# A change to a kernel

A Trainium2 kernel in Tile for eight cores. Each change is traced through the code before it is run; then its result is given, and at the end why.

## The inputs

From the reference program:

~~~python
kernel_name = 'mk_seq_postln_d1_jaxref_r8_38e36b'
~~~

The reference program's inputs, by name, type and shape, before any split over the cores:

~~~text
L0_attn_x: bfloat16 [32, 256, 128]
L0_attn_in_proj_w: bfloat16 [512, 128]
L0_attn_in_proj_b: bfloat16 [512]
L0_attn_conv_w: bfloat16 [256, 1, 4]
L0_attn_conv_b: bfloat16 [256]
L0_attn_A_log: bfloat16 [256, 16]
L0_attn_B_param: bfloat16 [256, 16]
L0_attn_C_param: bfloat16 [256, 16]
L0_attn_log_dt: bfloat16 [256]
L0_attn_out_proj_w: bfloat16 [128, 256]
L0_attn_out_proj_b: bfloat16 [128]
L0_ffn_shared_w1: bfloat16 [256, 128]
L0_ffn_shared_w2: bfloat16 [128, 256]
L0_ffn_expert_w1: bfloat16 [8, 256, 128]
L0_ffn_expert_w2: bfloat16 [8, 128, 256]
L0_ffn_router_w: bfloat16 [8, 128]
L0_ffn_ln_gamma: bfloat16 [128]
L0_ffn_ln_beta: bfloat16 [128]
~~~

## The kernel

This version passes the check below. Parts that the changes do not touch are left out, as marked.

~~~python
import concourse.bass as bass
from concourse import mybir
from concourse.masks import make_identity
BF = mybir.dt.bfloat16
F32 = mybir.dt.float32
ALU = mybir.AluOpType
ACTF = mybir.ActivationFunctionType
AX = mybir.AxisListType.X
PSUM = bass.MemoryType.PSUM
SHARD = ("core_a", "core_b", "hbm")
EPS = 1e-5
def input_shard_spec():
    return {
        "L0_attn_x": (SHARD, None, None),
        "L0_attn_A_log": (SHARD, None),
        "L0_attn_B_param": (SHARD, None),
        "L0_attn_C_param": (SHARD, None),
        "L0_attn_log_dt": (SHARD,),
        "L0_ffn_expert_w1": (SHARD, None, None),
        "L0_ffn_expert_w2": (SHARD, None, None),
    }
def kernel(tc, ins, outs):
    nc = tc.nc
# ... lines 24 to 32 stand in the diff
def _body(tc, nc, ins, out, cp, wk, psz, psa, psm):
    A = {k.replace("L0_attn_", "").replace("L0_ffn_", ""): v for k, v in ins.items()}
    kscr = nc.dram_tensor("kscr", [32, 320], BF)
    def sb(shape, dt, name):
        return cp.tile(shape, dt, name=name)
    EWall = sb([128, 8, 4, 128], BF, "EWall")
    U = [sb([128, 1024], BF, f"U{c}") for c in range(2)]
    Yr = [sb([128, 4, 256], BF, f"Yr{i}") for i in range(2)]
    OUTg = [sb([128, 8, 2, 128], BF, f"OUTg{b}") for b in range(4)]
    kpar = sb([4, 4, 128], BF, "kpar")
    ldt = sb([4, 8], BF, "ldt")
    xs = sb([128, 4, 2, 128], BF, "xs")
    wx = sb([128, 2, 2, 128], BF, "wx")
    cw = sb([128, 2, 4], BF, "cw")
    cb = sb([128, 2], BF, "cb")
    ib = sb([128, 2], BF, "ib")
    ibr = sb([1, 256], BF, "ibr")
    gb = sb([128, 2], BF, "gb")
    wq = sb([128, 2, 4, 128], BF, "wq")
    opw = sb([128, 256], BF, "opw")
    rw = sb([8, 128], BF, "rw")
    bo = sb([128, 128], BF, "bo")
    ipw = A["in_proj_w"]
    warm = sb([128, 512], BF, "warm")
    ident = sb([128, 128], BF, "ident")
    tau = sb([128, 256], F32, "tau")
    xT = sb([128, 4, 259], BF, "xT")
    ones1 = sb([1, 1], BF, "ones1")
    kmask = sb([128, 4, 32], BF, "kmask")
    kpad = sb([32, 320], BF, "kpad")
    onesm = sb([128, 128], BF, "onesm")
# ... lines 64 to 97 stand in the diff
            nc.scalar.activation(hT[:, 256:512], ph[:, 2:4].rearrange("p t k -> p (t k)"), ACTF.Identity,
                                 bias=gbf[:, 1:2], scale=gbf[:, 0:1])
        else:
# ... lines 101 to 196 stand in the diff
        nc.scalar.dma_start(out=ldt[:], in_=A["log_dt"].rearrange("(g c) -> g c", g=4))
        make_identity(nc, ident[:])
        nc.sync.dma_start(out=kpar[:, 0, :], in_=A["A_log"].rearrange("(g c) n -> g (c n)", g=4))
        nc.scalar.dma_start(out=cw[:].rearrange("p c t -> p (c t)"),
                            in_=A["conv_w"].rearrange("(p c) o t -> p (c o t)", c=2))
        nc.gpsimd.iota(tau[:], [[1, 256]], base=0, channel_multiplier=0, allow_small_or_imprecise_dtypes=True)
        nc.gpsimd.memset(xT[:, :, 0:3], 0.0)
        cctx = tc.collective(replica_groups=[list(range(8))], sems=5,
                             shared_outs=[EWall[:], U[0][:], U[1][:], Yr[0][:], Yr[1][:]])
        with cctx as cc:
            nc.sync.dma_start(out=wx[:, 0].rearrange("p c k -> p (c k)"),
                              in_=ipw[0:256, :].rearrange("(p c) k -> p (c k)", c=2))
            nc.sync.dma_start(out=kpar[:, 1, :], in_=A["B_param"].rearrange("(g c) n -> g (c n)", g=4))
            nc.sync.dma_start(out=kpar[:, 2, :], in_=A["C_param"].rearrange("(g c) n -> g (c n)", g=4))
            nc.gpsimd.dma_start(out=ib[:], in_=A["in_proj_b"][0:256].rearrange("(p c) -> p c", c=2))
            nc.gpsimd.dma_start(out=cb[:], in_=A["conv_b"].rearrange("(p c) -> p c", c=2))
            diag = sb([128, 2, 4, 128], BF, "diag")
            for ct in range(2):
                nc.gpsimd.tensor_tensor(diag[:, ct], ident[:].unsqueeze(1).broadcast_to([128, 4, 128]),
                                        cw[:, ct, :].unsqueeze(2).broadcast_to([128, 4, 128]), ALU.mult)
            nc.gpsimd.memset(kmask[:], 1.0)
            nc.gpsimd.affine_select(out=kmask[:], in_=kmask[:], pattern=[[128, 4], [-16, 32]], base=0,
                                    channel_multiplier=1, compare_op=ALU.is_ge, fill=0.0)
            nc.gpsimd.affine_select(out=kmask[:], in_=kmask[:], pattern=[[-128, 4], [16, 32]], base=15,
                                    channel_multiplier=-1, compare_op=ALU.is_ge, fill=0.0)
            nc.gpsimd.dma_start(out=ibr[:], in_=A["in_proj_b"][256:512].rearrange("(o d) -> o d", o=1))
            nc.gpsimd.memset(ones1[:], 1.0)
            nc.gpsimd.memset(kpad[:, 0:64], 0.0)
            nc.gpsimd.memset(onesm[:], 1.0 / 128)
            nc.gpsimd.memset(mhalf[:], -0.5)
            opb = sb([128, 8, 4, 8], BF, "opb")
            ibp = sb([1, 8, 4, 8], BF, "ibp")
            nc.sync.dma_start(out=wx[:, 1], in_=ipw[256:512, :].rearrange("(c p) k -> p c k", c=2))
            for o, (n1, n2) in enumerate((("expert_w1", "expert_w2"), ("shared_w1", "shared_w2"))):
                w1 = A[n1]
                w2 = A[n2]
                if o == 0:
                    w1 = w1.rearrange("e f d -> (e f) d")
                    w2 = w2.rearrange("e f d -> (e f) d")
                nc.sync.dma_start(out=wq[:, o, 0:2, :], in_=w1.rearrange("(h p) d -> p h d", h=2))
                nc.sync.dma_start(out=wq[:, o, 2:4, :].rearrange("p h d -> p (h d)"), in_=w2[:, :])
                if o == 0:
# ... lines 239 to 245 stand in the diff
            warmup(5)
            nc.vector.tensor_copy(kpar[:, 3, :].rearrange("g (c n) -> g c n", n=16),
                                  ldt[:].unsqueeze(2).broadcast_to([4, 8, 16]))
            kp2 = psm.tile([128, 4, 4], BF, name="kp2", tag="m")
            for i in (0, 3):
                nc.tensor.transpose(kp2[:, i, :], kpar[:, i, :], ident[0:4, 0:4])
            rate = sb([128, 4], F32, "rate")
            edt = sb([128, 4], F32, "edt")
            wgt = sb([128, 4], F32, "wgt")
            kps = sb([128, 4, 4], F32, "kps")
            nc.vector.tensor_copy(kps[:, 0::3, :], kp2[:, 0::3, :])
            nc.vector.tensor_tensor(rate[:], kps[:, 0, :], kps[:, 3, :], ALU.add)
            nc.scalar.activation(edt[:], kps[:, 3, :], ACTF.Exp)
            nc.scalar.activation(rate[:], rate[:], ACTF.Exp)
            kE = sb([128, 4, 256], BF, "kE")
            for g in range(4):
                nc.scalar.activation(kE[:, g, :], tau[:], ACTF.Exp, scale=rate[:, g:g + 1])
            WT = sb([128, 2, 4, 128], BF, "WT")
            W2T = sb([128, 8, 4, 8], BF, "W2T")
            def wtap(ct):
                pw = psm.tile([128, 4, 128], F32, name="pw", tag="m")
                nc.tensor.matmul(pw[:], wx[:, 0, ct, :], diag[:, ct], start=True, stop=True)
                if ct == 0:
                    nc.vector.tensor_copy(WT[:, ct], pw[:])
                else:
                    nc.scalar.copy(WT[:, ct], pw[:])
            for bp in range(2):
                px = psz.tile([128, 2, 2, 128], BF, name="px", tag="z")
                for b in range(2):
                    for tt in range(2):
                        nc.tensor.transpose(px[:, b, tt, :], xs[:, 2 * bp + b, tt, :], ident[:])
                nc.vector.tensor_copy(xT[:, 2 * bp:2 * bp + 2, 3:259].rearrange("k b (p t) -> k b p t", t=2),
                                      px[:].rearrange("k b t p -> k b p t"))
            klhs = sb([128, 4, 32], BF, "klhs")
            kp3 = psm.tile([128, 2, 4], BF, name="kp3", tag="m")
            for i in (1, 2):
                nc.tensor.transpose(kp3[:, i - 1, :], kpar[:, i, :], ident[0:4, 0:4])
            nc.vector.tensor_tensor(wgt[:], edt[:], kp3[:, 0, :], ALU.mult)
            warmup(1)
            wtap(0)
            nc.vector.tensor_tensor(wgt[:], wgt[:], kp3[:, 1, :], ALU.mult)
            nc.vector.tensor_tensor(klhs[:], kmask[:], wgt[:].unsqueeze(2).broadcast_to([128, 4, 32]), ALU.mult)
            warmup(1)
            wtap(1)
            cwf = sb([128, 2, 4], F32, "cwf")
            bu = sb([128, 2], F32, "bu")
            pc = sb([128, 2, 3], F32, "pc")
            cws = sb([128, 2], F32, "cws")
            nc.vector.tensor_tensor(cwf[:], cw[:], ib[:].unsqueeze(2).broadcast_to([128, 2, 4]), ALU.mult)
            nc.vector.tensor_copy(pc[:, :, 2:3], cwf[:, :, 0:1])
            nc.vector.tensor_reduce(cws[:], cwf[:], AX, ALU.add)
            nc.vector.tensor_tensor(pc[:, :, 1:2], pc[:, :, 2:3], cwf[:, :, 1:2], ALU.add)
            nc.vector.tensor_tensor(bu[:], cws[:], cb[:], ALU.add)
            nc.vector.tensor_tensor(pc[:, :, 0:1], pc[:, :, 1:2], cwf[:, :, 2:3], ALU.add)
            sc = sb([128, 2, 3], F32, "sc")
            hs = sb([128, 2, 3], F32, "hs")
            nhs = sb([128, 2, 3], F32, "nhs")
            EW = sb([128, 2, 4, 128], BF, "EW")
            qa = [sb([128, 4, 128], BF, f"qa{o}") for o in range(2)]
            qb = [sb([128, 4, 128], BF, f"qb{o}") for o in range(2)]
            def quant1(o):
                nc.vector.tensor_reduce(sc[:, o, 0:2], wq[:, o, 0:2, :], AX, ALU.add, apply_absolute_value=True)
                nc.vector.tensor_reduce(sc[:, o, 2:3], wq[:, o, 2:4, :].rearrange("p h d -> p (h d)"), AX, ALU.add,
                                        apply_absolute_value=True)
            def quant2(o):
                nc.vector.tensor_scalar(sc[:, o, 0:2], sc[:, o, 0:2], 1.0 / 128, EPS, ALU.mult, ALU.max)
                nc.vector.tensor_scalar(sc[:, o, 2:3], sc[:, o, 2:3], 1.0 / 256, EPS, ALU.mult, ALU.max)
                nc.vector.tensor_scalar(hs[:, o], sc[:, o], 0.5, None, ALU.mult)
                nc.vector.tensor_scalar(nhs[:, o], sc[:, o], -0.5, None, ALU.mult)
            def quant3(o, j):
                lo, hi = ((0, 1), (1, 2), (2, 4))[j]
                nc.vector.tensor_scalar(qa[o][:, lo:hi, :], wq[:, o, lo:hi, :], hs[:, o, j:j + 1], sc[:, o, j:j + 1],
                                        ALU.is_gt, ALU.mult)
                nc.vector.tensor_scalar(qb[o][:, lo:hi, :], wq[:, o, lo:hi, :], nhs[:, o, j:j + 1], sc[:, o, j:j + 1],
                                        ALU.is_lt, ALU.mult)
            def quant4(o):
                nc.vector.tensor_tensor(qa[o][:], qa[o][:], qb[o][:], ALU.subtract)
            def quant_t(o):
                pe = psm.tile([128, 4, 128], BF, name="pe", tag="m")
                for j in range(4):
                    nc.tensor.transpose(pe[:, j, :], qa[o][:, j, :], ident[:])
                nc.vector.tensor_copy(EW[:, o], pe[:])
            u = [sb([128, 4, 256], BF, f"u{c}") for c in range(2)]
            T = [sb([128, 8, 256], BF, f"T{q}") for q in range(2)]
            def loadT(eng, q, h):
                eng.dma_start(out=T[q][64 * h:64 * h + 64], in_=bass.AP(kscr[:, :].tensor, 1 + (16 * h + 8 * q) * 320,
                                                                        [[1, 64], [320, 8], [1, 256]]))
            def upart(ct, bp):
                pu = psz.tile([128, 2, 256], F32, name="pu", tag="z")
# ... lines 335 to 337 left out
                nc.vector.tensor_tensor(pu[:, :, 0:3], pu[:, :, 0:3], pc[:, ct, :].unsqueeze(1).broadcast_to([128, 2, 3]),
                                        ALU.subtract)
                nc.scalar.activation(u[ct][:, bp * 2:bp * 2 + 2, ::-1], pu[:], ACTF.Silu, bias=bu[:, ct:ct + 1])
            def usend(ct):
                return cc.remote_dma_broadcast_einops(
                    U[ct][:], u[ct][:].rearrange("p b t -> p (b t)"),
                    remote_sem=cc.sems[ct], rearrange="R (S a) f -> S (R a) f", sizes={"a": 16})
            upart(0, 0)
            kps2 = psm.tile([32, 256], F32, name="kps2", tag="m")
# ... lines 347 to 354 left out
            quant3(0, 0)
            upart(1, 0)
            quant3(0, 1)
            quant3(0, 2)
            upart(1, 1)
            uinc.append(usend(1))
            nc.sync.dma_start(out=rw[:], in_=A["router_w"][:, :])
            nc.sync.dma_start(out=bo[:], in_=A["out_proj_b"].rearrange("(o d) -> o d", o=1).broadcast_to([128, 128]))
# ... lines 363 to 367 left out
            pw2 = psm.tile([128, 2, 128], BF, name="pw2", tag="m")
            for ct in range(2):
                nc.tensor.transpose(pw2[:, ct, :], wx[:, 1, ct, :], ident[:])
            nc.vector.tensor_copy(W2T[:].rearrange("k i j r -> k r i j"),
                                  pw2[:].rearrange("k c (r i j) -> k (c r) i j", r=4, i=8))
            nc.gpsimd.iota(vidx[:], [[0, 4], [-1, 8]], base=8, channel_multiplier=0, allow_small_or_imprecise_dtypes=True)
            ibp4 = sb([1, 8, 4, 32], BF, "ibp4")
            nc.vector.tensor_copy(ibp4[:], ibp[:].rearrange("o i j r -> o i (j r)").unsqueeze(2).broadcast_to([1, 8, 4, 32]))
            pb2 = psm.tile([128, 8], F32, name="pb2", tag="m")
            for i in range(8):
                nc.tensor.matmul(pb2[:, i:i + 1], ibp4[:, i].rearrange("o b q -> o (b q)"), ones1[:], start=True, stop=True)
            b2 = sb([128, 8], F32, "b2")
            nc.vector.tensor_copy(b2[:], pb2[:])
            quant4(0)
            quant_t(0)
            gate2 = [sb([128, 2, 2, 256], BF, f"gate2{i}") for i in range(2)]
            def gates(q, h):
                pg = psz.tile([128, 2, 256], F32, name="pg", tag="z")
                for ii in range(2):
                    i = 4 * h + 2 * q + ii
                    for b in range(4):
                        nc.tensor.matmul(pg[32 * b:32 * b + 32, ii, :], W2T[:, i].rearrange("k j r -> k (j r)"),
                                         xT[:, b, 3:259], start=True, stop=True, tile_position=(0, 32 * b))
                for ii in range(2):
                    i = 4 * h + 2 * q + ii
                    nc.scalar.activation(gate2[q][:, h, ii], pg[:, ii], ACTF.Silu, bias=b2[:, i:i + 1])
            opb4 = sb([128, 8, 4, 32], BF, "opb4")
            nc.vector.tensor_copy(opb4[:], opb[:].rearrange("o i j r -> o i (j r)").unsqueeze(2).broadcast_to([128, 8, 4, 32]))
            UT = [sb([128, 4, 8, 4, 8], BF, f"UT{c}") for c in range(2)]
            idh = ident[:].rearrange("p (r h a) -> p h r a", r=8, h=2)
            idm = sb([128, 2, 64], BF, "idm")
            nc.vector.tensor_copy(idm[:].rearrange("p h (r a) -> p h r a", r=8), idh)
            cen = sb([128, 128], BF, "cen")
            nc.vector.tensor_tensor(cen[:], ident[:], onesm[:], ALU.subtract)
            def utrans(ct, kk):
                pt = psz.tile([128, 2, 4, 64], F32, name="pt", tag="z")
                for k2 in range(2):
                    k = 2 * kk + k2
                    for b in range(4):
                        s0 = b * 256 + (3 - k) * 64
                        for h in range(2):
                            nc.tensor.matmul(pt[64 * h:64 * h + 64, k2, b, :], U[ct][:, s0:s0 + 64], idm[:, h],
                                             start=True, stop=True, tile_position=(0, 64 * h))
                dst = UT[ct][:, 2 * kk:2 * kk + 2].rearrange("s k a b r -> s k b r a")
                src = pt[:].rearrange("s k b (r a) -> s k b r a", r=8)
                for k2 in range(2):
                    if kk == 0 or ct == 0:
                        nc.vector.tensor_copy(dst[:, k2], src[:, k2])
                    else:
                        nc.scalar.copy(dst[:, k2], src[:, k2])
            opT = sb([128, 8, 128], BF, "opT")
            def opw_t(h):
                po = psm.tile([128, 4, 128], F32, name="po", tag="m")
                for i in range(4):
                    nc.tensor.matmul(po[:, i, :], opb4[:, 4 * h + i].rearrange("o b q -> o (b q)"), cen[:], start=True,
                                     stop=True)
                nc.scalar.copy(opT[:, 4 * h:4 * h + 4], po[:])
            gates(0, 0)
            gates(0, 1)
            cc.wait_inc(cc.sems[0], uinc[0], acquire=[U[0][:]])
            utrans(0, 0)
            utrans(0, 1)
            gates(1, 0)
            gates(1, 1)
            quant1(1)
            quant2(1)
            cc.wait_inc(cc.sems[1], uinc[1], acquire=[U[1][:]])
            utrans(1, 0)
            utrans(1, 1)
            opw_t(0)
            opw_t(1)
            po2 = psm.tile([128, 8], BF, name="po2", tag="m")
            nc.tensor.transpose(po2[:], rw[:], ident[0:8, 0:8])
            rwT = sb([128, 8], BF, "rwT")
            nc.vector.tensor_copy(rwT[:], po2[:])
            bom = sb([128, 1], F32, "bom")
            nc.vector.tensor_reduce(bom[:], bo[:], AX, ALU.add)
            nc.vector.tensor_scalar(bom[:], bom[:], 1.0 / 128, None, ALU.mult)
            bo4 = sb([128, 2, 128], BF, "bo4")
            nc.vector.tensor_scalar(bo4[:], bo[:].unsqueeze(1).broadcast_to([128, 2, 128]), bom[:, 0:1], None, ALU.subtract)
# ... lines 448 to 454 stand in the diff
                pY = [psz.tile([128, 2, 256], F32, name="pY", tag="z") for _ in range(2)]
                for ii in range(2):
                    for k in range(4):
                        for j in range(4):
                            for h in range(2):
                                ap = 2 * (2 * q + ii) + j // 2
                                nc.tensor.matmul(
                                    pY[h][32 * j:32 * j + 32, ii, 64 * k:256],
                                    UT[j % 2][64 * h:64 * h + 64, k, ap].rearrange("s b r -> s (b r)"),
                                    T[q][64 * h:64 * h + 64, 4 * ii + j, 0:256 - 64 * k],
                                    start=(k == 0), stop=(k == 3), tile_position=(64 * h, 32 * j))
                nc.vector.tensor_copy(Ys[q][:, 0], pY[0][:])
                nc.scalar.copy(Ys[q][:, 1], pY[1][:])
                yinc.append(cc.remote_dma_broadcast_einops(
                    Yr[q][:].rearrange("p i t -> p (i t)"), Ys[q][:].rearrange("p h i t -> p (h i t)"),
                    remote_sem=cc.sems[2 + q], rearrange="R (j b S) f -> S (b j R) f", sizes={"j": 4, "b": 4}))
# ... lines 471 to 482 stand in the diff
            for q in range(2):
                cc.wait_inc(cc.sems[2 + q], yinc[q], acquire=[Yr[q][:]])
                g = wk.tile([128, 4, 256], BF, name="g", tag="g")
                nc.vector.tensor_tensor(g[:], Yr[q][:], gate2[q][:].rearrange("p h i t -> p (h i) t"), ALU.mult)
                for h in range(2):
                    for ii in range(2):
                        for tt in range(2):
                            for b in range(4):
                                nc.tensor.matmul(prv[b][:, tt * 128:tt * 128 + 128], g[32 * b:32 * b + 32, 2 * h + ii, tt::2],
                                                 opT[32 * b:32 * b + 32, 4 * h + 2 * q + ii, :], start=False,
# ... lines 493 to 528 stand in the diff
                    nc.tensor.matmul(pz[:, f, :], W[:, f, :], rhs[:], start=True, stop=True)
                nc.scalar.activation(se[:], pz[:], ACTF.Silu)
            else:
                for f in range(2):
                    pz = psz.tile([128, N], F32, name="pz", tag="z")
                    nc.tensor.matmul(pz[:], W[:, f, :], rhs[:], start=True, stop=True)
                    nc.scalar.activation(se[:, f, :], pz[:], ACTF.Silu)
            st8[k, "se"] = se
        def w2(k):
# ... lines 538 to 581 stand in the diff
~~~

## The check

Each version is built for the chip and then run in the instruction-level simulator with its race detector on. The run must end, and the outputs must be finite and agree with the reference within bounds. A version can fail by a data race, a semaphore race, a deadlock, NaN or inf, wrong values, a read of memory that it has not written, or a refusal by the build. The simulator fills memory that was never written with NaN and refuses most reads of bytes that still belong to an earlier tile. Tile gives a tile its slot at its first write; tiles of one tag take their slots in the order in which the code first writes them, while other ready work may be reordered; a deadlock over slots is found when the kernel is built.

## Change 1, to the kernel above

~~~diff
--- before.py
+++ after.py
@@ -24,9 +24,10 @@
     with (
         tc.sbuf_pool(name="cst", bufs=1) as cp,
         tc.sbuf_pool(name="wk", bufs=2) as wk,
-        tc.tile_pool(name="psz", bufs=4, space=PSUM) as psz,
+        tc.tile_pool(name="psz", bufs=3, space=PSUM) as psz,
         tc.tile_pool(name="psa", bufs=2, space=PSUM) as psa,
         tc.tile_pool(name="psm", bufs=2, space=PSUM) as psm,
+        tc.manual_schedule(),
         nc.allow_non_contiguous_dma(reason="small parameter vectors, toeplitz reads"),
     ):
         _body(tc, nc, ins, outs[0], cp, wk, psz, psa, psm)
@@ -64,34 +65,46 @@
     mhalf = sb([128, 8], F32, "mhalf")
     vidx = sb([128, 4, 8], F32, "vidx")
     chunks = [(0, 2), (2, 1), (3, 1)]
-    hc = sb([128, 4, 2, 128], BF, "hc")
+    hc = sb([128, 8, 128], BF, "hc")
     C = [dict() for _ in chunks]
-    mv = [wk.tile([128, 2, 2], F32, name="mv", tag=f"mv{b}", bufs=1) for b in range(4)]
-    s = [wk.tile([128, 2], F32, name="s", tag=f"s{b}", bufs=1) for b in range(4)]
-    s1 = [wk.tile([128, 2], F32, name="s1", tag=f"s1{b}", bufs=1) for b in range(4)]
+    halves = [dict(), dict()]
+    for hd in halves:
+        for nm in ("mv", "va", "ve", "s", "s1"):
+            hd[nm] = sb([128, 4, 2] if nm == "mv" else [128, 4], F32, f"{nm}{id(hd) == id(halves[1])}")
     def stats(b):
+        hd = halves[b // 2]
         st = wk.tile([128, 2, 6], F32, name="st", tag="st")
-        va = wk.tile([128, 2], F32, name="va", tag="va")
         for t in range(2):
-            nc.vector.bn_stats(st[:, t, :], hc[:, b, t, :])
+            nc.vector.bn_stats(st[:, t, :], hc[:, 2 * b + t, :])
         for t in range(2):
-            nc.vector.bn_aggr(mv[b][:, t, :], st[:, t, :])
-        nc.vector.tensor_scalar(va[:], mv[b][:, :, 1], 1.0 + EPS, EPS * EPS, ALU.mult, ALU.add)
-        nc.gpsimd.tensor_tensor(s[b][:], va[:], mhalf[:, 0:2], ALU.pow)
-    def ln1(c):
+            nc.vector.bn_aggr(hd["mv"][:, 2 * (b % 2) + t, :], st[:, t, :])
+        if b % 2:
+            nc.vector.tensor_scalar(hd["va"][:], hd["mv"][:, :, 1], 1.0 + EPS, EPS * EPS, ALU.mult, ALU.add)
+            nc.gpsimd.tensor_tensor(hd["s"][:], hd["va"][:], mhalf[:, 0:4], ALU.pow)
+    def s1pow(h):
+        hd = halves[h]
+        nc.gpsimd.tensor_scalar(hd["ve"][:], hd["mv"][:, :, 1], EPS, None, ALU.add)
+        nc.gpsimd.tensor_tensor(hd["s1"][:], hd["ve"][:], mhalf[:, 0:4], ALU.pow)
+    def tiles(c):
         b0, nb = chunks[c]
-        n = 2 * nb
-        d = C[c]
-        ph = psm.tile([128, n, 128], F32, name="ph", tag="m")
-        for t in range(n):
-            b = b0 + t // 2
+        return range(2 * b0, 2 * b0 + 2 * nb)
+    def ln1_mm(c):
+        d = C[c]
+        n = len(tiles(c))
+        d["ph"] = psm.tile([128, n, 128], F32, name="ph", tag="m")
+        for i, t in enumerate(tiles(c)):
             dg = wk.tile([128, 128], BF, name="dg", tag="dg", bufs=4)
-            if c == 0 and t % 2:
-                nc.scalar.mul(dg[:], ident[:], s[b][:, t % 2:t % 2 + 1])
+            sc_ = halves[t // 4]["s"][:, t % 4:t % 4 + 1]
+            if c == 0 and i % 2:
+                nc.scalar.mul(dg[:], ident[:], sc_)
             else:
-                nc.vector.tensor_scalar(dg[:], ident[:], s[b][:, t % 2:t % 2 + 1], None, ALU.mult)
-            nc.tensor.matmul(ph[:, t, :], hc[:, b, t % 2, :], dg[:], start=True, stop=True)
-        hT = wk.tile([128, n * 128], BF, name="hT", tag=f"hT{c}", bufs=1)
+                nc.vector.tensor_scalar(dg[:], ident[:], sc_, None, ALU.mult)
+            nc.tensor.matmul(d["ph"][:, i, :], hc[:, t, :], dg[:], start=True, stop=True)
+    def ln1_hT(c):
+        d = C[c]
+        n = len(tiles(c))
+        ph = d["ph"]
+        hT = sb([128, n * 128], BF, f"hT{c}")
         if c == 0:
             nc.vector.tensor_scalar(hT[:, 0:256], ph[:, 0:2].rearrange("p t k -> p (t k)"), gbf[:, 0:1], gbf[:, 1:2],
                                     ALU.mult, ALU.add)
@@ -101,96 +114,115 @@
             nc.vector.tensor_scalar(hT[:], ph[:].rearrange("p t k -> p (t k)"), gbf[:, 0:1], gbf[:, 1:2],
                                     ALU.mult, ALU.add)
         d["hT"] = hT
-    def resid(c):
-        b0, nb = chunks[c]
-        d = C[c]
-        d["dx"] = []
-        with tc.issue_after(d["anchor"].ins):
-            for b in range(b0, b0 + nb):
-                ve = wk.tile([128, 2], F32, name="ve", tag="ve")
-                nc.gpsimd.tensor_scalar(ve[:], mv[b][:, :, 1], EPS, None, ALU.add)
-                nc.gpsimd.tensor_tensor(s1[b][:], ve[:], mhalf[:, 0:2], ALU.pow)
-                for t in range(2):
-                    dx = wk.tile([128, 128], BF, name="dx", tag="dx", bufs=4)
-                    nc.gpsimd.tensor_scalar(dx[:], ident[:], s1[b][:, t:t + 1], None, ALU.mult)
-                    d["dx"].append(dx)
-    def router1(c):
-        d = C[c]
-        n = 2 * chunks[c][1]
-        pl = psm.tile([128, n, 8], F32, name="pl", tag="m")
+    def logits(c):
+        d = C[c]
+        n = len(tiles(c))
+        d["pl"] = psm.tile([128, n, 8], F32, name="pl", tag="m")
         for t in range(n):
-            nc.tensor.matmul(pl[:, t, :], d["hT"][:, t * 128:(t + 1) * 128], rwT[:], start=True, stop=True)
-        lm = wk.tile([128, n], F32, name="lm", tag=f"lm{c}", bufs=1)
-        dl = wk.tile([128, n, 8], F32, name="dl", tag=f"dl{c}", bufs=1)
-        vv = wk.tile([128, n, 8], F32, name="vv", tag=f"vv{c}", bufs=1)
-        v = wk.tile([128, n], BF, name="v", tag=f"v{c}", bufs=1)
-        nc.vector.tensor_reduce(lm[:], pl[:], AX, ALU.max)
-        nc.vector.tensor_tensor(dl[:], pl[:], lm[:].unsqueeze(2).broadcast_to([128, n, 8]), ALU.subtract)
+            nc.tensor.matmul(d["pl"][:, t, :], d["hT"][:, t * 128:(t + 1) * 128], rwT[:], start=True, stop=True)
+    def route(c):
+        d = C[c]
+        n = len(tiles(c))
+        lm = sb([128, n], F32, f"lm{c}")
+        dl = sb([128, n, 8], F32, f"dl{c}")
+        vv = sb([128, n, 8], F32, f"vv{c}")
+        d["v"] = sb([128, n], BF, f"v{c}")
+        nc.vector.tensor_reduce(lm[:], d["pl"][:], AX, ALU.max)
+        nc.vector.tensor_tensor(dl[:], d["pl"][:], lm[:].unsqueeze(2).broadcast_to([128, n, 8]), ALU.subtract)
         nc.vector.scalar_tensor_tensor(vv[:], dl[:], 0.0, vidx[:, 0:n], ALU.is_ge, ALU.mult)
-        d["anchor"] = nc.vector.tensor_reduce(v[:], vv[:], AX, ALU.max)
-        d["v"], d["dl"] = v, dl
-        pv = psm.tile([128, n * 128], F32, name="pv", tag="m")
+        nc.vector.tensor_reduce(d["v"][:], vv[:], AX, ALU.max)
+        d["dl"] = dl
+    def spread_mm(c):
+        d = C[c]
+        n = len(tiles(c))
+        d["pv"] = psm.tile([128, n * 128], F32, name="pv", tag="m")
         for t in range(n):
-            nc.tensor.matmul(pv[:, t * 128:(t + 1) * 128], d["v"][:, t:t + 1].broadcast_to([128, 128]), ident[:],
+            nc.tensor.matmul(d["pv"][:, t * 128:(t + 1) * 128], d["v"][:, t:t + 1].broadcast_to([128, 128]), ident[:],
                              start=True, stop=True)
-        vb = wk.tile([128, n * 128], BF, name="vb", tag=f"vb{c}", bufs=1)
-        nc.vector.tensor_copy(vb[:], pv[:])
-        d["vb"] = vb
-    def gate(c):
-        d = C[c]
-        n = 2 * chunks[c][1]
-        th = wk.tile([128, n, 8], F32, name="th", tag=f"th{c}", bufs=1)
-        den = wk.tile([128, n, 8], F32, name="den", tag=f"den{c}", bufs=1)
-        gs = wk.tile([128, n], F32, name="gs", tag=f"gs{c}", bufs=1)
+    def spread(c):
+        d = C[c]
+        n = len(tiles(c))
+        d["vb"] = sb([128, n * 128], BF, f"vb{c}")
+        nc.vector.tensor_copy(d["vb"][:], d["pv"][:])
+    def gate_a(c):
+        d = C[c]
+        n = len(tiles(c))
+        th = d["th"] = sb([128, n, 8], F32, f"th{c}")
+        den = d["den"] = sb([128, n, 8], F32, f"den{c}")
         nc.scalar.activation(th[:], d["dl"][:], ACTF.Tanh, scale=-0.5)
         nc.gpsimd.tensor_scalar(den[:], th[:], 1.0, None, ALU.add)
-        nc.vector.reciprocal(den[:], den[:])
         nc.gpsimd.tensor_scalar(th[:], th[:], -1.0, 1.0, ALU.mult, ALU.add)
-        nc.gpsimd.tensor_tensor(th[:], th[:], den[:], ALU.mult)
-        nc.vector.tensor_reduce(gs[:], th[:], AX, ALU.add)
-        nc.vector.reciprocal(gs[:], gs[:])
-        d["gate"] = gs
-    def shared_out(c):
-        d = C[c]
-        n = 2 * chunks[c][1]
-        sx = wk.tile([128, n, 128], F32, name="sx", tag=f"sx{c}", bufs=1)
-        nc.scalar.copy(sx[:], d["pS"][:])
-        d["sx"] = sx
-    def final(c):
-        d = C[c]
-        n = 2 * chunks[c][1]
-        pR = d["pR"]
-        st2 = wk.tile([128, n, 6], F32, name="st2", tag=f"st2{c}", bufs=1)
-        mv2 = wk.tile([128, n, 2], F32, name="mv2", tag=f"mv2{c}", bufs=1)
-        rs = wk.tile([128, n], F32, name="rs", tag=f"rs{c}", bufs=1)
-        zf = wk.tile([128, n, 128], F32, name="zf", tag=f"zf{c}", bufs=1)
-        OUT = wk.tile([128, n, 128], BF, name="OUT", tag=f"OUT{c}", bufs=1)
+    def gate_b(c):
+        d = C[c]
+        nc.vector.reciprocal(d["den"][:], d["den"][:])
+        nc.gpsimd.tensor_tensor(d["th"][:], d["th"][:], d["den"][:], ALU.mult)
+    def gate_c(c):
+        d = C[c]
+        n = len(tiles(c))
+        gs = d["gs"] = sb([128, n], F32, f"gs{c}")
+        ge = d["ge"] = sb([128, n], F32, f"ge{c}")
+        nc.vector.tensor_reduce(gs[:], d["th"][:], AX, ALU.add)
+        nc.gpsimd.tensor_tensor(ge[:], gs[:], gs[:], ALU.mult)
+        nc.gpsimd.tensor_scalar(ge[:], ge[:], EPS, None, ALU.mult)
+    def resid(c):
+        d = C[c]
+        d["dx"] = []
+        for t in tiles(c):
+            dx = wk.tile([128, 128], BF, name="dx", tag="dx", bufs=4)
+            nc.gpsimd.tensor_scalar(dx[:], ident[:], halves[t // 4]["s1"][:, t % 4:t % 4 + 1], None, ALU.mult)
+            d["dx"].append(dx)
+    def resid_mm(c):
+        d = C[c]
+        n = len(tiles(c))
+        for i, t in enumerate(tiles(c)):
+            nc.tensor.matmul(d["pS"][:, i, :], d["dx"][i][:], hc[:, t, :], start=False, stop=(i == n - 1))
+    def mix(c):
+        d = C[c]
+        n = len(tiles(c))
+        d["sx"] = sb([128, n, 128], BF, f"sx{c}")
         for t in range(n):
-            nc.vector.scalar_tensor_tensor(zf[:, t, :], pR[:, t, :], d["gate"][:, t:t + 1], d["sx"][:, t, :],
-                                           ALU.mult, ALU.add)
+            nc.scalar.mul(d["sx"][:, t, :], d["pS"][:, t, :], d["gs"][:, t:t + 1])
+    def mix_mm(c):
+        d = C[c]
+        nc.tensor.matmul(d["pR"][:].rearrange("p t k -> p (t k)"), ident[:],
+                         d["sx"][:].rearrange("p t k -> p (t k)"), start=False, stop=False)
+    def final_a(c):
+        d = C[c]
+        n = len(tiles(c))
+        st2 = sb([128, n, 6], F32, f"st2{c}")
+        mv2 = d["mv2"] = sb([128, n, 2], F32, f"mv2{c}")
+        rs = d["rs"] = sb([128, n], F32, f"rs{c}")
         for t in range(n):
-            nc.vector.bn_stats(st2[:, t, :], zf[:, t, :])
+            nc.vector.bn_stats(st2[:, t, :], d["pR"][:, t, :])
         for t in range(n):
             nc.vector.bn_aggr(mv2[:, t, :], st2[:, t, :])
-        nc.vector.tensor_scalar(rs[:], mv2[:, :, 1], EPS, None, ALU.add)
+        nc.vector.tensor_tensor(rs[:], mv2[:, :, 1], d["ge"][:], ALU.add)
         nc.gpsimd.tensor_tensor(rs[:], rs[:], mhalf[:, 0:n], ALU.pow)
-        for t in range(n):
-            nc.vector.tensor_scalar(OUT[:, t, :], zf[:, t, :], mv2[:, t, 0:1], rs[:, t:t + 1],
-                                    ALU.subtract, ALU.mult)
-        return OUT
-    def send(c, OUT):
-        b0, nb = chunks[c]
-        for i in range(nb):
-            b = b0 + i
-            sem = co.sems[b]
-            inc = co.remote_dma_broadcast_einops(
-                OUTg[b][:].rearrange("p r t d -> p r (t d)"),
-                OUT[:, 2 * i:2 * i + 2].rearrange("p t d -> p (t d)"),
-                remote_sem=sem, repeat="R p f -> S p R f")
-            co.wait_inc(sem, inc, acquire=[OUTg[b][:]])
-            nc.sync.dma_start(out=out.rearrange("(r b) (p t) d -> b p r (t d)", b=4, t=2)[b],
-                              in_=OUTg[b][:].rearrange("p r t d -> p r (t d)"))
-    with tc.manual_schedule():
+    def final_b(c, ts, eng):
+        d = C[c]
+        n = len(tiles(c))
+        if "OUT" not in d:
+            d["OUT"] = sb([128, n, 128], BF, f"OUT{c}")
+            d["nm"] = sb([128, n], F32, f"nm{c}")
+        if eng == "act":
+            nc.vector.scalar_tensor_tensor(d["nm"][:], d["mv2"][:, :, 0], -1.0, d["rs"][:], ALU.mult, ALU.mult)
+        for t in ts:
+            if eng == "act":
+                nc.scalar.activation(d["OUT"][:, t, :], d["pR"][:, t, :], ACTF.Identity, bias=d["nm"][:, t:t + 1],
+                                     scale=d["rs"][:, t:t + 1])
+            else:
+                nc.vector.tensor_scalar(d["OUT"][:, t, :], d["pR"][:, t, :], d["mv2"][:, t, 0:1], d["rs"][:, t:t + 1],
+                                        ALU.subtract, ALU.mult)
+    def send(c, i):
+        b = chunks[c][0] + i
+        inc = co.remote_dma_broadcast_einops(
+            OUTg[b][:].rearrange("p r t d -> p r (t d)"),
+            C[c]["OUT"][:, 2 * i:2 * i + 2].rearrange("p t d -> p (t d)"),
+            remote_sem=co.sems[b], repeat="R p f -> S p R f")
+        co.wait_inc(co.sems[b], inc, acquire=[OUTg[b][:]])
+        nc.sync.dma_start(out=out.rearrange("(r b) (p t) d -> b p r (t d)", b=4, t=2)[b],
+                          in_=OUTg[b][:].rearrange("p r t d -> p r (t d)"))
+    if True:
         nc.vector.memset(warm[:], 0.0)
         nc.sync.dma_start(out=xs[:].rearrange("p b t d -> p b (t d)"),
                           in_=A["x"].rearrange("b (p t) d -> p b (t d)", t=2))
@@ -239,7 +271,7 @@
                     nc.sync.dma_start(out=opw[:], in_=A["out_proj_w"][:, :])
             nc.gpsimd.tensor_copy(ibp[:], ibr[:].rearrange("o (r i j) -> o i j r", r=8, i=8))
             nc.gpsimd.tensor_copy(opb[:], opw[:].rearrange("o (r i j) -> o i j r", r=8, i=8))
-            pwm = psa.tile([128, 512], F32, name="pwm", tag="r")
+            pwm = psa.tile([128, 512], F32, name="pwm", tag="r", bufs=2)
             def warmup(n):
                 for _ in range(n):
                     nc.tensor.matmul(pwm[:], warm[:, 0:128], warm[:], start=True, stop=True)
@@ -448,7 +480,6 @@
             gbf = sb([128, 2], F32, "gbf")
             nc.vector.tensor_copy(gbf[:], gb[:])
             quant3(1, 0)
-            quant3(1, 1)
             Ys = [sb([128, 2, 2, 256], BF, f"Ys{i}") for i in range(2)]
             yinc = []
             for q in range(2):
@@ -471,12 +502,14 @@
             einc = cc.remote_dma_broadcast_einops(
                 EWall[:].rearrange("p r j k -> p r (j k)"), EW[:, 0].rearrange("p j k -> p (j k)"),
                 remote_sem=cc.sems[4], repeat="R p f -> S p R f")
-            prv = [psz.tile([128, 256], F32, name="pr", tag="z") for b in range(4)]
+            prv = [psz.tile([128, 256], F32, name="pr", tag="z") for b in range(3)]
+            prv.append(psa.tile([128, 256], F32, name="pr3", tag="s", bufs=1))
             for b in range(4):
                 nc.tensor.matmul(prv[b][:], onesm[:], bo4[:].rearrange("o t d -> o (t d)"), start=True, stop=False)
                 for tt in range(2):
                     nc.tensor.matmul(prv[b][:, tt * 128:tt * 128 + 128], xT[:, b, 3 + tt::2], cen[:], start=False,
                                      stop=False)
+            quant3(1, 1)
             quant3(1, 2)
             quant4(1)
             warmup(3)
@@ -493,36 +526,52 @@
                                                  stop=(q == 1 and h == 1 and ii == 1 and tt == 1), tile_position=(32 * b, 0))
             cc.wait_inc(cc.sems[4], einc, acquire=[EWall[:]])
             for b in range(4):
-                nc.scalar.copy(hc[:, b].rearrange("p t d -> p (t d)"), prv[b][:])
-                if b < 2:
-                    stats(b)
-            ln1(0)
-            quant_t(1)
-            router1(0)
+                nc.scalar.copy(hc[:, 2 * b:2 * b + 2].rearrange("p t d -> p (t d)"), prv[b][:])
+                stats(b)
     with tc.collective(replica_groups=[list(range(8))], sems=4, shared_outs=[o[:] for o in OUTg]) as co:
+        steps = [(c, e) for c in range(3) for e in (8, 0, 1, 2, 3, 4, 5, 6, 7)]
+        fill = {
+            0: [lambda: route(0), lambda: s1pow(0), lambda: resid(0), lambda: spread_mm(0), lambda: spread(0)],
+            1: [lambda: gate_a(0), lambda: ln1_mm(1)],
+            2: [lambda: ln1_hT(1), lambda: logits(1)],
+            3: [lambda: gate_b(0), lambda: route(1), lambda: spread_mm(1), lambda: s1pow(1)],
+            4: [lambda: spread(1), lambda: ln1_mm(2), lambda: gate_a(1)],
+            5: [lambda: gate_c(0), lambda: resid_mm(0), lambda: ln1_hT(2), lambda: logits(2), lambda: resid(1)],
+            6: [lambda: mix(0), lambda: route(2), lambda: spread_mm(2), lambda: gate_b(1)],
+            7: [lambda: mix_mm(0), lambda: spread(2), lambda: gate_a(2)],
+            8: [lambda: gate_c(1), lambda: resid(2)],
+            10: [lambda: final_a(0), lambda: gate_b(2)],
+            12: [lambda: resid_mm(1), lambda: final_b(0, (1, 3), "act"), lambda: final_b(0, (0,), "dve")],
+            13: [lambda: final_b(0, (2,), "dve"), lambda: send(0, 0), lambda: send(0, 1), lambda: mix(1)],
+            14: [lambda: mix_mm(1), lambda: gate_c(2)],
+            19: [lambda: final_a(1)],
+            21: [lambda: final_b(1, (1,), "act"), lambda: final_b(1, (0,), "dve"), lambda: send(1, 0), lambda: resid_mm(2)],
+            22: [lambda: mix(2)],
+            23: [lambda: mix_mm(2)],
+        }
         st8 = {}
-        def masked(k):
-            if k >= len(steps):
+        def mask(k):
+            if k >= len(steps) or steps[k][1] == 8:
                 return
             c, e = steps[k]
-            if e == 8:
+            n = len(tiles(c))
+            M = st8[k, "M"] = wk.tile([128, n * 128], BF, name="M", tag=f"M{n}", bufs=4)
+            nc.vector.tensor_scalar(M[:], C[c]["vb"][:], float(8 - e), None, ALU.is_equal)
+        def masked(k):
+            if k >= len(steps) or steps[k][1] == 8:
                 return
-            n = 2 * chunks[c][1]
-            d = C[c]
-            M = wk.tile([128, n * 128], BF, name="M", tag=f"M{n}", bufs=4)
-            hm = wk.tile([128, n * 128], BF, name="hm", tag=f"hm{n}", bufs=3)
-            (nc.gpsimd if c == 1 and e % 2 else nc.vector).tensor_scalar(M[:], d["vb"][:], float(8 - e), None,
-                                                                         ALU.is_equal)
-            nc.vector.tensor_tensor(hm[:], d["hT"][:], M[:], ALU.mult)
-            st8[k, "hm"] = hm
+            c, e = steps[k]
+            n = len(tiles(c))
+            hm = st8[k, "hm"] = wk.tile([128, n * 128], BF, name="hm", tag=f"hm{n}", bufs=3)
+            nc.vector.tensor_tensor(hm[:], C[c]["hT"][:], st8[k, "M"][:], ALU.mult)
         def w1(k):
             c, e = steps[k]
-            n = 2 * chunks[c][1]
+            n = len(tiles(c))
             N = n * 128
             d = C[c]
             W = EW[:, 1] if e == 8 else EWall[:, e]
             rhs = d["hT"] if e == 8 else st8[k, "hm"]
-            se = wk.tile([128, 2, N], BF, name="se", tag=f"se{n}", bufs=2)
+            se = wk.tile([128, 2, N], BF, name="se", tag=f"se{n}", bufs=3)
             if n == 2:
                 pz = psz.tile([128, 2, N], F32, name="pz", tag="z")
                 for f in range(2):
@@ -538,44 +587,37 @@
             if k < 0:
                 return
             c, e = steps[k]
-            b0, nb = chunks[c]
-            n = 2 * nb
+            n = len(tiles(c))
             d = C[c]
             W = EW[:, 1] if e == 8 else EWall[:, e]
             se = st8[k, "se"]
             if e == 8:
-                acc = d["pS"] = psm.tile([128, n, 128], F32, name="pS", tag="m")
-                for t in range(n):
-                    nc.tensor.matmul(acc[:, t, :], d["dx"][t][:], hc[:, b0 + t // 2, t % 2, :], start=(t == 0), stop=False)
+                d["pS"] = psa.tile([128, n, 128], F32, name="pS", tag="s", bufs=1)
             elif e == 0:
-                acc = d["pR"] = psa.tile([128, n, 128], F32, name="pR", tag="r")
-            else:
-                acc = d["pR"]
+                d["pR"] = psa.tile([128, n, 128], F32, name="pR", tag="r", bufs=2)
+            acc = d["pS"] if e == 8 else d["pR"]
             for t in range(n):
                 for f in range(2):
                     nc.tensor.matmul(acc[:, t, :], se[:, f, t * 128:(t + 1) * 128], W[:, 2 + f, :],
-                                     start=(e == 0 and t == 0 and f == 0),
-                                     stop=(e in (7, 8) and t == n - 1 and f == 1))
-        steps = [(c, e) for c in range(3) for e in (8, 0, 1, 2, 3, 4, 5, 6, 7)]
-        fill = {
-            1: [lambda: shared_out(0), lambda: ln1(1), lambda: stats(3)],
-            2: [lambda: router1(1), lambda: resid(1)],
-            4: [lambda: gate(0)],
-            5: [lambda: ln1(2)],
-            6: [lambda: router1(2), lambda: resid(2)],
-            9: [lambda: send(0, final(0))],
-            10: [lambda: shared_out(1)],
-            12: [lambda: gate(1), lambda: gate(2)],
-            18: [lambda: send(1, final(1))],
-            19: [lambda: shared_out(2)],
-        }
-        resid(0)
-        stats(2)
+                                     start=(e in (0, 8) and t == 0 and f == 0),
+                                     stop=(e == 7 and t == n - 1 and f == 1))
+        ln1_mm(0)
+        ln1_hT(0)
+        quant_t(1)
+        logits(0)
         for k in range(len(steps)):
             w1(k)
             w2(k - 1)
-            masked(k + 1)
+            if k:
+                masked(k + 1)
             for f in fill.get(k, ()):
                 f()
+            if k == 0:
+                mask(1)
+                masked(1)
+            mask(k + 2)
         w2(len(steps) - 1)
-        send(2, final(2))
+        final_a(2)
+        final_b(2, (1,), "act")
+        final_b(2, (0,), "dve")
+        send(2, 0)
~~~

### Trace

1. The diff, hunk by hunk.
- Pools: `psz` goes from 4 to 3 bufs, and `tc.manual_schedule()` now covers the whole body. Before, it closed ahead of the second collective.
- Statistics: `hc` becomes [128,8,128]. Per-half tiles `mv/va/ve/s/s1` come from `cp`. `ln1` is split into `ln1_mm` and `ln1_hT`.
- Router, gate, residual and final functions are split. New are `ge`, `nm`, a BF `sx`, `mix` and `mix_mm`. `zf` and `issue_after` go.
- `pwm` gets `bufs=2`. `quant3(1, 1)` moves below the sends.
- `prv` takes three "z" tiles plus `pr3` on psa tag "s".
- All four `stats` run in the first collective. `ln1`, `quant_t(1)` and `logits(0)` move into the second.
- The `fill` table is rewritten, `mask` is separated from `masked`, `pS` moves to tag "s", and `se` gets `bufs=3`.

2. PSUM space: "z" takes 3 banks, "r" 2, "s" 1 and "m" 2, which is 8 of 8. `pS` and `pR` at n=4 are 4·128·4 = 2048 bytes, one bank each. `pr3` is 1 KiB and pads to a bank. The sum fits exactly.

3. Do three "z" slots stall the attention part? Each q makes two `pY`. For q=1 the first `pY` takes the third slot. The second needs one of the q=0 tiles released, such as `pY[0]`, which `nc.vector.tensor_copy(Ys[q][:, 0], pY[0][:])` has already read in code order. `prv[0..2]` then fill all three slots. No printed line allocates "z" between them and the `hc` copies: `quant3`, `quant4`, `warmup` and the `Yr` loop use none. `w1(0)` takes its `pz` after those copies. No cycle arises.

4. Tag "s", one slot: `pr3`, `pS(0)`, `pS(1)`, `pS(2)`. `pr3` is last read by the `hc` copy at b=3. `pS(0)` is written by `w2(0)` at k=1 and last read by `mix(0)` at k=6. `pS(1)` is written by `w2(9)` at k=10 and read by `mix(1)` at k=13. `pS(2)` is written at k=19 and read at k=22. Each release precedes the next first write.

5. Tag "r", two slots: `pwm` ends with the last `warmup`. `pR(0)` is first written by `w2(1)` at k=2 and last read by `final_b(0, (2,), "dve")` at k=13. `pR(1)` starts at k=11 in the other slot. `pR(2)` starts at k=20, after k=13.

6. Tag "m", two slots: `ph0, pe, pl0, pv0, ph1, pl1, pv1, ph2, pl2, pv2`. It is enough for each tile here that the one two before it is released, and "needs" below means that. `pl0` needs `ph0`, read by `ln1_hT(0)`. `pv0` needs `pe`, copied in `quant_t(1)`. `ph1` at k=1 needs `pl0`, read by `route(0)` at k=0. `pl1` at k=2 needs `pv0`, read by `spread(0)`. `pv1` at k=3 needs `ph1`, read by `ln1_hT(1)` at k=2. `ph2` at k=4 needs `pl1`, read by `route(1)` at k=3. `pl2` at k=5 needs `pv1`, read by `spread(1)`. `pv2` at k=6 needs `ph2`, read at k=5. With manual order every wait points backwards in the code.

7. Do the written-bits survive moving the residual to the end of the `pS` group? `start=(e in (0, 8) and t == 0 and f == 0)` clears the whole bank once. The Trainium skill's PSUM page says a write without first_mm overwrites where the bit is clear and adds where it is set. So t=0,f=0 starts, t=0,f=1 adds, t=1,f=0 overwrites, t=1,f=1 adds, and so on to t=3. `resid_mm(0)` at k=5 then finds all 512 columns set and adds. It sets `stop` at i=3.

8. `mix_mm(0)` at k=7 adds to `pR(0)`, whose columns were all written at k=2. The group closes in `w2(8)` at k=9, and `final_a(0)` reads at k=10. Chunk 1: `resid_mm` at 12, `mix` at 13, `mix_mm` at 14, last expert `w2(17)` at k=18, `final_a(1)` at 19. Chunk 2: 21, 22, 23, then `w2(26)` after the loop and `final_a(2)`. No add comes before its bank's start or after the read.

9. Masks. At k=0 `masked(1)` is skipped by `if k:`, and the fill makes `vb0`. Then `mask(1)`, `masked(1)` and `mask(2)` run. k=1: `w1(1)` has `hm`, `masked(2)` has its `M`, and `mask(3)` follows. k=7: `mask(9)` returns because step 9 is e=8. k=8: `mask(10)` reads `vb1` from k=4. k=17: `mask(19)` reads `vb2` from k=7. k=25: `mask(27)` returns on the length. `M` holds at most two or three of its four slots. Every key exists before its read.

10. Half-statistics: b=0,1 fill `mv` rows 0..3 of half 0, and only at odd b do `va` and `s` read all four. `tiles` gives 0..3, 4..5 and 6..7, so `halves[t // 4]` and `t % 4` match. `s1pow(0)` precedes `resid(0)`; `s1pow(1)` at k=3 precedes `resid(1)` at k=5. The names end in False and True, so they do not collide.

11. `dx` has 4 slots. `resid(0)` takes four, freed by `resid_mm(0)`, which stands before `resid(1)` in fill 5. `resid(1)` and `resid(2)` take two each. Could the k=8 request wait on k=12? No: all four were freed at k=5.

12. Arithmetic: earlier z was pR/g + pS. Now pR + g·pS is g times that. Its variance scales by g², and `ge` = g²·EPS scales the epsilon too, so normalisation gives the same result. `nm` = −mean·rs, and Identity with `scale=rs`, `bias=nm` equals the Vector form. `gs` stays unreciprocated, as this needs. `sx` is now rounded to BF, about one output rounding on one term. That is the only numerical loss, and the bound is not printed.

13. Operand legality: GpSimd touches only `th`, `den`, `gs`, `ge`, `rs`, `mv`, `ve`, `s` and `ident`, all in SBUF. `bn_stats` and the final `tensor_scalar` read one PSUM tensor each. The `mix_mm` output is 512 fp32 columns at most, with BF operands. ScalarE and VectorE both read the `pR` bank in `final_b`; Tile tracks bank overlap within a tensor and orders them.

14. Outputs: chunk 0 writes t=1,3 on ScalarE and 0 on VectorE at k=12, then 2 at k=13 before both sends. Chunks 1 and 2 write t=1 and t=0 before `send`. The semaphores are `co.sems[0..3]`, one broadcast and one wait each, with `wait_inc` before the `OUTg` read.

15. Moved reads: `quant3(1, 1)` still precedes `quant4(1)`. `quant_t(1)` writes `EW[:, 1]` while the broadcast source is `EW[:, 0]`, disjoint bytes, and it precedes `w1(0)`. `EWall` is acquired before the first collective closes. `se` alone adds a few KiB of SBUF, while `zf` goes and `sx` becomes BF.

16. No fault is found. The riskiest new access is `mix_mm` accumulating into an open `pR` group. It is closed by `w2` at e=0 having written every column first and by `stop` waiting for e=7. Left over are the BF rounding of `sx` and the whole-body manual schedule, whose code order contains no backward dependence. The forecast is that the version passes.

Verdict before the run: it passes the check (chance of passing: 84 in 100).

### Result

The version passed the check.

## Why change 1 passed

A near version deadlocked:

~~~text
concourse.bass_interp.DeadlockException: Deadlock detected!
Tile pr_658 (needed by I-668, InstMatmult from kernel.py::507) is waiting for a slot of tag 'z' of pool 'psz' (bufs=3); all of that tag's slots are held by pr_655, pr_656, pr_657.
If the tiles on a line above must be live at the same time, raise bufs= for their tag or give some of them another tag.
Core 0, ins I-669, InstMatmult from kernel.py::509 deadlocked waiting for instruction I-668, InstMatmult from kernel.py::507 to start in instruction I-669
Core 0, ins I-670, InstMatmult from kernel.py::509 deadlocked waiting for instruction I-668, InstMatmult from kernel.py::507 to start in instruction I-670
[cut]
~~~

From that version to this one:

~~~diff
--- before.py
+++ after.py
@@ -503,5 +503,6 @@
                 EWall[:].rearrange("p r j k -> p r (j k)"), EW[:, 0].rearrange("p j k -> p (j k)"),
                 remote_sem=cc.sems[4], repeat="R p f -> S p R f")
-            prv = [psz.tile([128, 256], F32, name="pr", tag="z") for b in range(4)]
+            prv = [psz.tile([128, 256], F32, name="pr", tag="z") for b in range(3)]
+            prv.append(psa.tile([128, 256], F32, name="pr3", tag="s", bufs=1))
             for b in range(4):
                 nc.tensor.matmul(prv[b][:], onesm[:], bo4[:].rearrange("o t d -> o (t d)"), start=True, stop=False)
~~~

`tc.tile_pool(name="psz", bufs=3, space=PSUM) as psz` leaves three "z" slots, but the attention output needs four accumulators live at once. The `for b in range(4)` loop opens all four with `start=True, stop=False`. They stop only in the `Yr` loop (`stop=(q == 1 and h == 1 and ii == 1 and tt == 1)`), and the `hc` copies that release them stand after that.

The near version took all four from "z". Its message says pr_658 waits for a slot held by pr_655, pr_656 and pr_657. I-668, from line 507, is the fourth tile's first write: by the hunk's line numbers, the `onesm` matmul. The later matmuls, I-669 and I-670 first, wait behind it, so no holder can finish. Tile found this while building.

Here `range(3)` fills "z" exactly, and `prv.append(psa.tile([128, 256], F32, name="pr3", tag="s", bufs=1))` gives the fourth its own slot. The next user of "s" is `pS`, first written by `w2(0)` at k=1, after `pr3` is copied into `hc`. Banks are 3+2+1+2 = 8. The rule, from the message: tiles live together need as many slots as there are tiles, or another tag.

On a chip. No chip run of this version is shown, and a pass in the simulator leaves that open.

The trace in hindsight. The forecast was right. Steps 3 and 4 decided it: `prv[0..2]` fill the three "z" slots, and `pr3` leaves "s" before `pS(0)` at k=1. Step 2's 8 banks recount. Step 13 is false in "GpSimd touches only `th`, `den`, `gs`, `ge`, `rs`, `mv`, `ve`, `s` and `ident`": the changed code also gives it `va`, `mhalf`, `s1` and `dx`, all `cp` or `wk` tiles in SBUF, so its conclusion stands. Step 16 ranks `mix_mm` as riskiest, while the near run shows that the fourth `prv` tile was a place that did break. The result settles step 12's doubt about BF rounding of `sx` for this check's inputs and bounds.

To carry over. When a change cuts a PSUM tag's `bufs`, count the tiles of that tag that are opened before the first of them is released; an accumulator moved to another tag with one slot must have a read-out that does not wait behind that tag's next first write.
